# A change to a kernel

A Trainium2 kernel in raw Bass. Each change is traced through the code before it is run; then its result is given, and at the end why.

## The inputs

The reference program's inputs, by name, type and shape:

~~~text
x: float32 [32, 64, 128, 128]
L0_conv_weights1: float32 [64, 64, 20, 20]
~~~

## The kernel

This version passes the check below. Parts that the changes do not touch are left out, as marked.

~~~python
# ... lines 1 to 3 stand in the diff
import numpy as np
FP32 = mybir.dt.float32
FP32R = mybir.dt.float32r
ALU = mybir.AluOpType
ACT = mybir.ActivationFunctionType
AX = mybir.AxisListType
B, C, H, W = 32, 64, 128, 128
MODES = 20
NPIX = H * W
PLANES = B * C
TILE = 128
TILES = PLANES // TILE
CHUNK = 16
CHUNKS = TILE // CHUNK
NCHUNK = PLANES // CHUNK
SLOTS = 4
HALF = 8
# ... lines 21 to 35 stand in the diff
T_STEP = 10
STEPS = TILE // HALF
HI_ACT = 7
RIGHT = 66
XSTEPS = SLOTS * CHUNK // HALF
EPS_NORM = 1e-5
EPS_SOBEL = 1e-8
SMALL = ["s1", "diffs", "s2", "mu", "tmp", "arg", "root", "scale", "new1", "new2", "isneg", "ms00", "m2",
         "xy", "var"]
MATS = ["flip", "flip2_neg", "flip_half", "flip2_neghalf", "smooth", "smooth_neg", "diff",
        "ident", "pair", "basis", "ones"]
def load_chunk(eng, buf, x_p, n, sem):
# ... lines 48 to 70 left out
    both = np.zeros((128, 128))
# ... lines 72 to 74 left out
    mats = np.stack([m[k] for k in MATS], 1)
    k2 = np.arange(MODES)
    w = n[:, None]
    second = np.zeros((128, NB, 3, MODES))
    for j in range(MODES + 1):
        late = th * (j + k2[None] * (w + 1))
# ... lines 81 to 90 left out
def build(nc, x, weights, mats_d, first_d, second_d, out):
    x_p = x.rearrange("b c h w -> h (b c) w")
    out_p = out.rearrange("b c h w -> h (b c) w")
    w_i = weights.rearrange("i o a b -> i o (a b)")
    keep = ExitStack()
    with keep:
        def sb(ctx, name, shape, dt=FP32):
            return ctx.enter_context(nc.sbuf_tensor(name, shape, dt))
        def ps(ctx, name, shape):
            words = int(np.prod(shape[1:]))
            flat = ctx.enter_context(nc.psum_tensor(name, [128, -(-words // 512) * 512], FP32))
            letters = "abcd"[:len(shape) - 1]
            sizes = dict(zip(letters, shape[1:]))
            return flat[:, 0:words].rearrange(f"p ({' '.join(letters)}) -> p {' '.join(letters)}", **sizes)
        def sem(name):
            return keep.enter_context(nc.semaphore(name))
        mats = sb(keep, "mats_sb", [128, len(MATS), 128])
        first = sb(keep, "first_sb", [128, PITCH])
        x_all = sb(keep, "xbuf", [128, XSTEPS * HALF * (W + 2)])
        xbuf = x_all[:, 0:SLOTS * CHUNK * W].rearrange("p (s n w) -> p s n w", s=SLOTS, w=W)
        xpad = x_all[:].rearrange("p (s n w) -> p s n w", s=XSTEPS, w=W + 2)
        modes = sb(keep, "modes", [128, TILES, MM])
        rows = sb(keep, "rows", [128, 2, TILES, TILE])
        mean1 = sb(keep, "mean1", [128, TILES])
# ... lines 115 to 130 stand in the diff
    return bass.ds((2 * t + q) * TILE + 4 * r, 4)
# ... lines 132 to 155 stand in the diff
        flips_ready = sem("p1_flips_ready")
        padded = sem("p1_padded")
        pe_first = sem("p1_pe_first")
        pe_mirror = sem("p1_pe_mirror")
        edge_in = sem("p1_edge_in")
        pe_edge = sem("p1_pe_edge")
        pe_second = sem("p1_pe_second")
        first_out = sem("p1_first_out")
# ... lines 164 to 168 left out
        fold_done = sem("p1_fold_done")
        edge_muled = sem("p1_edge_muled")
        edge_summed = sem("p1_edge_summed")
        tile_done = sem("p1_tile_done")
        summed = sem("p1_summed")
        chunk_done = sem("p1_chunk_done")
        stats_pe = sem("p1_stats_pe")
        HALVES = 2 * CHUNKS
# ... lines 177 to 183 left out
        def is_first(i):
            return isinstance(i, int) and i == 0
# ... lines 186 to 190 left out
        def _(sp):
            load_chunk(sp, xbuf[:, 0], x_p, 0, x_in[0])
            sp.dma_start(mats[:], mats_d).then_inc(consts_in, 16)
            sp.dma_start(first[:], first_d).then_inc(consts_in, 16)
            for s in range(1, SLOTS):
                load_chunk(sp, xbuf[:, s], x_p, s, x_in[s])
            sp.dma_start(second[:], second_d).then_inc(second_in, 16)
            with sp.Fori(0, NCHUNK // SLOTS - 1) as j:
# ... lines 199 to 204 stand in the diff
                nc.gpsimd.memset(part[:, :, :, 0:RIGHT:RIGHT - 1].bitcast(FP32), 0.0).then_inc(padded, 1)
            def fold(i, k):
                pool.wait_ge(mirrored, i * HALVES + 2 * k + 4)
                if not (is_first(i) and k < 2):
                    pool.wait_ge(chunk_done, i * CHUNKS + k - 1)
                p = prod[:, k % 2]
                nc.gpsimd.tensor_tensor(folded[:, k % 2], p[:, :, 0:32], p[:, :, 32:64], ALU.add).then_inc(fold_done, 1)
            def tile(i, par):
                for k in range(CHUNKS):
                    for g in range(2):
                        pool.wait_ge(hi_ready, i * HALVES + 2 * k + g + 1)
                        nc.gpsimd.tensor_tensor(x_lo[:, g, :, 1:65],
                                                xbuf[:, k % SLOTS, HALF * g:HALF * (g + 1), 64:],
                                                x_hi[:, g, :, 1:65].bitcast(FP32), ALU.subtract).then_inc(lo_ready, 1)
# ... lines 219 to 225 left out
        def _(pe):
# ... lines 227 to 233 left out
            def second_axis(i, par, k):
# ... lines 235 to 237 left out
                edge = 2 * SPLIT
                for t in range(per_chunk * k, min(per_chunk * (k + 1), NB)):
                    j = t if t <= MODES else t - MODES
                    lo, hi = max(2 * j - 1, 0), min(2 * j + 2, 2 * MODES)
                    for bank, (a, b) in enumerate(((lo, min(hi, edge)), (max(lo, edge), hi))):
# ... lines 243 to 245 left out
                        for c in range(2):
                            side = slice(64 * c, 64 * (c + 1))
                            mm = nc.tensor.matmul(
# ... lines 249 to 251 left out
                if k == CHUNKS - 2:
                    mm.then_inc(pe_second, 1)
            def edges(i, par):
                pe.wait_ge(edge_in, (i + 1) * CHUNKS)
                pe.wait_ge(edge_muled, i + 2)
                for a, flip in enumerate(("flip_half", "flip2_neghalf")):
# ... lines 258 to 263 stand in the diff
                    for c in range(2):
                        side = slice(64 * c, 64 * (c + 1))
                        mm = nc.tensor.matmul(t_ps[g][side, p, :], xbuf[:, k % SLOTS, HALF * g + p, side], first[:],
                                              start=True, stop=True)
                mm.then_inc(pe_first, 1)
            def mirror(i, k, g):
                pe.wait_ge(mirrored, i * HALVES + 2 * k + g + 1)
                pe.wait_ge(lo_ready, i * HALVES + 2 * k + g + 1)
                for n, part in enumerate((x_hi, x_lo)):
                    nc.tensor.matmul(z_ps[g][:], flips[:, 0, :], part[:, g, :, 2:66],
                                     start=n == 0, stop=False)
                    mm = nc.tensor.matmul(z_ps[g][:], flips[:, 1, :], part[:, g, :, 0:64],
                                          start=False, stop=n == 1)
                mm.then_inc(pe_mirror, 1)
            def tile(i, par):
                for k in range(CHUNKS):
                    pe.wait_ge(x_in[k % SLOTS], arrived(i, k))
                    first_axis(i, k, 0)
                    first_axis(i, k, 1)
                    if not is_first(i) and k < CHUNKS - 1:
                        second_axis(i - 1, 1 - par, k)
                    mirror(i, k, 0)
# ... lines 286 to 304 stand in the diff
            act.sem_inc(modes_out, 1)
            def high(i, k, g):
                act.wait_ge(x_in[k % SLOTS], arrived(i, k))
                act.wait_ge(pe_mirror, i * HALVES + 2 * k + g + 1)
                nc.scalar.activation(x_hi[:, g, :, 1:65], xbuf[:, k % SLOTS, HALF * g:HALF * (g + 1), 64:],
                                     ACT.Copy).then_inc(hi_ready, 1)
            def copy_modes(i):
                act.wait_ge(pe_second, i + 3)
                na, nb = SPLIT, MODES - SPLIT
                for dst, which in ((modes, 0), (late, 1)):
# ... lines 315 to 318 left out
                    last = nc.scalar.activation(d[:, na:, :], rb[:, :, which, :], ACT.Copy)
# ... lines 320 to 349 left out
        def _(dve):
# ... lines 351 to 356 left out
            def edges(i, par):
# ... lines 358 to 363 left out
                nc.vector.tensor_reduce(edge_sum[:], edge_prod[:].rearrange("p n b a -> p n (b a)"),
                                        axis=AX.X, op=ALU.add).then_inc(edge_summed, 1)
# ... lines 366 to 373 left out
            def tile(i, par):
                for k in range(CHUNKS):
                    slot = k % SLOTS
                    xs = xbuf[:, slot]
                    for g in range(2):
                        dve.wait_ge(squared, i * HALVES + 2 * k + g + 1)
                        p0 = CHUNK * k + HALF * g
                        nc.vector.tensor_reduce(rows[:, 1, bass.ds(i, 1), p0:p0 + HALF], square[:, g],
                                                axis=AX.X, op=ALU.add).then_inc(summed, 1)
                        dve.wait_ge(pe_mirror, i * HALVES + 2 * k + g + 3)
                        if g == 0 and not (is_first(i) and k < 2):
                            dve.wait_ge(fold_done, i * CHUNKS + k - 1)
                        nc.vector.tensor_tensor(prod[:, k % 2, HALF * g:HALF * (g + 1), 0:64],
                                                xs[:, HALF * g:HALF * (g + 1), 0:64][:, :, ::-1],
                                                z_ps[g][:], ALU.mult).then_inc(mirrored, 1)
                    if k:
                        sums(i, k - 1)
                    elif not is_first(i):
                        sums(i - 1, CHUNKS - 1)
                    if k == 2 and not is_first(i):
                        edges(i - 1, 1 - par)
# ... lines 395 to 523 stand in the diff
            nc.tensor.matmul(pair_ps[:].rearrange("p a t -> p (a t)"), mat("pair"),
                             small[:, n1:n1 + 2, :].rearrange("p a t -> p (a t)"), start=True, stop=True)\
                .then_inc(paired, 1)
            for n in range(2 * TILES // WIDE):
                pe.wait_ge(diag_ready, n + 1)
                if n >= 2:
                    pe.wait_ge(wide_out, n - 1)
                nc.tensor.matmul(wide_ps[n % 2][:], mat("ones"), diag[:, n % 2],
                                 start=True, stop=True).then_inc(widened, 1)
# ... lines 533 to 580 stand in the diff
            done = [0]
            def link(ins):
                done[0] += 1
                ins.then_inc(chain, 1)
                dve.wait_ge(chain, done[0])
            V = nc.vector
            s1, diffs, s2, mu, tmp, arg, root, scale, new1, new2, isneg, ms00, m2, xy, var = (
# ... lines 588 to 605 left out
            dve.sem_inc(scale_ready, 1)
            m = modes[:, 0:DVE_SCALED]
            V.tensor_tensor(m, m, scale[:, 0:DVE_SCALED].unsqueeze(2).to_broadcast([128, DVE_SCALED, MM]), ALU.mult)\
# ... lines 609 to 639 stand in the diff
            inverse_root(2)
            V.tensor_copy(mscale[:, 0, :], scale)
            V.tensor_scalar(mscale[:, 1, :], scale, -1.0, None, ALU.mult)
            link(V.tensor_tensor(ms00, modes[:, :, 0], scale, ALU.mult))
# ... lines 644 to 651 left out
            link(V.tensor_scalar(mean1[:], pair_ps[:, 0, :], 1.0 / (2 * NPIX), None, ALU.mult))
            link(V.tensor_tensor(tmp, mean1[:], mean1[:], ALU.mult))
            link(V.scalar_tensor_tensor(var, pair_ps[:, 1, :], 1.0 / (2 * NPIX), tmp, ALU.mult, ALU.subtract))
            link(V.tensor_scalar(var, var, 0.0, EPS_NORM, ALU.max, ALU.add))
# ... lines 656 to 669 stand in the diff
        coef_t = sb(ctx, "coef_t", [128, 2, TILE, PITCH])
        v_sb = sb(ctx, "v_sb", [128, 2, HALF // 2, W])
        pairs = sb(ctx, "pairs", [128, 2, HALF, W + 2])
# ... lines 673 to 677 left out
        t_ps = v_ps[:, 0]
        y_ps = ps(ctx, "y_ps", [128, 2, HALF // 2, W])
        g_ps = [ps(ctx, f"g_ps{h}", [128, 2, 4, W]) for h in range(2)]
        tile0_ps = [g_ps[0][:, 0], g_ps[0][:, 1], g_ps[1][:, 0], g_ps[1][:, 1], y_ps[:, 0], y_ps[:, 1]]
        stored = [sem(f"p2_stored{s}") for s in range(XSTEPS)]
        setup = sem("p2_setup")
# ... lines 684 to 690 stand in the diff
        coef_ready = sem("p2_coef_ready")
        pe_t = sem("p2_pe_t")
        coef_out = sem("p2_coef_out")
# ... lines 694 to 706 left out
        PSTEPS = 2 * STEPS
# ... lines 708 to 722 left out
        def beyond(i, r):
            return isinstance(i, int) and at(i, r) >= ALL
        def pair_of(i, r):
            return i * (PERIOD // PSTEPS) + r // PSTEPS
        def group(i, r):
# ... lines 728 to 734 stand in the diff
                done = sp.snap(t * PSTEPS + r + 1)
                for q in range(2):
                    sp.wait_ge(finished[q], done)
                    sp.dma_start(out_p[:, planes_of(t, r, q), :], x_of(xpad, r % XSTEPS)[:, 4 * q:4 * q + 4, :])\
                        .then_inc(stored[r % XSTEPS], 16)
            def load_next(t, r):
                count = sp.snap((t * (PSTEPS // XSTEPS) + r // XSTEPS + 1) * 32)
                sp.wait_ge(stored[r % XSTEPS], count)
# ... lines 743 to 755 left out
        def _(pool):
# ... lines 757 to 759 left out
            def neighbours(i, r):
                pool.wait_ge(centred, at(i, r) + 1)
                plane = xpad[:, r % XSTEPS]
                nc.gpsimd.tensor_tensor(pairs[:, r % 2, :, 0:W + 1], plane[:, :, 0:W + 1], plane[:, :, 1:W + 2],
                                        ALU.add).then_inc(paired, 1)
            def low(i, r):
                pool.wait_ge(hi_ready, at(i, r) + 1)
                nc.gpsimd.tensor_tensor(p_lo[:, r % 2, :, 0:W + 1], pairs[:, r % 2, :, 0:W + 1],
                                        p_hi[:, r % 2, :, 0:W + 1].bitcast(FP32), ALU.subtract).then_inc(lo_ready, 1)
            def step(i, r):
                if not beyond(i, r + 1):
                    low(i, r + 1)
                if not beyond(i, r + 3):
                    pool.wait_ge(lo_ready, at(i, r) + 2)
# ... lines 774 to 781 stand in the diff
        @block.tensor
        def _(pe):
            def transposes(i, r, g):
# ... lines 785 to 788 left out
                for j in range(4 * g, min(4 * g + 4, NB)):
                    mm = nc.tensor.transpose(t_ps[:, j - 4 * g, :], coef[:, j].rearrange("p q k -> p (q k)"), mat("ident"))
                mm.then_inc(pe_t, 1)
            def second_axis(i, r, after_group=None):
                if after_group is not None:
                    pe.wait_ge(coef_out, (pair_of(i, r) + 1) * TGRP + after_group + 1)
                if not before(i, r, 1):
                    pe.wait_ge(v_out, at(i, r))
                for m in range(2):
                    p0 = r % PSTEPS * 4 + 2 * m
                    for q in range(2):
                        k = slice(64 * q, 64 * q + NB)
                        mm = nc.tensor.matmul(
# ... lines 802 to 861 left out
        def _(act):
# ... lines 863 to 867 left out
            def copy_v(i, r):
                act.wait_ge(pe_v, at(i, r) + 1)
                if not before(i, r, 2):
                    act.wait_ge(pe_y, at(i, r) - 1)
                nc.scalar.activation(v_sb[:, r % 2].rearrange("p (q m) w -> p q m w", q=2), v_ps[:, :, 0:2],
                                     ACT.Copy).then_inc(v_out, 1)
# ... lines 874 to 879 left out
            def square_down(i, r, h):
                act.wait_ge(pe_down, at(i, r) * 2 + h + 1)
                f = g_ps[h][:, 1].rearrange("p n w -> p (n w)")
# ... lines 883 to 893 stand in the diff
                m = modes[:, bass.ds(2 * t + q, 1), :].rearrange("p t (a b) -> p (t a) b", b=n)
                c0, c1, s1 = slice(0, n), slice(1, n + 1), slice(n + 1, 2 * n + 1)
                plus, minus = (mscale[:, a, bass.ds(2 * t + q, 1)] for a in range(2))
                if part == 0:
                    nc.scalar.activation(coef[:, c0, q, c0], m, ACT.Copy, scale=plus).then_inc(coef_main, 1)
                elif part == 1:
                    nc.scalar.activation(coef[:, n + 1:2 * n, q, n + 1:2 * n], m[:, 1:, 1:], ACT.Copy, scale=minus)
                elif part == 2:
                    nc.scalar.activation(coef[:, s1, q, c1], m, ACT.Copy, scale=minus)
                else:
                    nc.scalar.activation(coef[:, c1, q, s1], m, ACT.Copy, scale=minus).then_inc(coef_ready, 1)
# ... lines 905 to 911 stand in the diff
                act.wait_ge(pe_t, g + 1)
                n = min(4, NB - 4 * g)
# ... lines 914 to 927 stand in the diff
                square_down(i, r, 1)
                n = r % PSTEPS - COEF_STEP
                if 0 <= n < 8 and not beyond(i, r - r % PSTEPS + PSTEPS):
                    if n == 0:
                        act.wait_ge(pe_t, (pair_of(i, r) + 1) * TGRP)
# ... lines 933 to 939 left out
        def _(dve):
# ... lines 941 to 947 left out
            def centre(i, r):
                dve.wait_ge(pe_y, at(i, r) + 1)
                dve.wait_ge(x_in[r % XSTEPS], (i * (PERIOD // XSTEPS) + r // XSTEPS + 1) * 32)
                xs = x_of(xpad, r).rearrange("p (k q) w -> p q k w", q=2)
                V.tensor_tensor(xs, xs, y_ps[:], ALU.add).then_inc(centred, 1)
            def add(i, r, h):
# ... lines 954 to 956 left out
                V.tensor_tensor(f, gx2[:, h], f, ALU.add).then_inc(added, 1)
            def coefficients(part):
                n = MODES
                m = modes[:, 0, :].rearrange("p (a b) -> p a b", b=n)
                c0, c1, s1 = slice(0, n), slice(1, n + 1), slice(n + 1, 2 * n + 1)
                if part == 0:
                    V.tensor_scalar(coef[:, c0, 0, c0], m, mscale[:, 0, 0:1], None, ALU.mult).then_inc(coef_main, 1)
                elif part == 1:
                    V.tensor_scalar(coef[:, n + 1:2 * n, 0, n + 1:2 * n], m[:, 1:, 1:], mscale[:, 1, 0:1], None, ALU.mult)
                elif part == 2:
                    V.tensor_scalar(coef[:, s1, 0, c1], m, mscale[:, 1, 0:1], None, ALU.mult)
                else:
                    V.tensor_scalar(coef[:, c1, 0, s1], m, mscale[:, 1, 0:1], None, ALU.mult)
# ... lines 970 to 984 stand in the diff
                copied = V.tensor_copy(stencil[:, n, :], mat(m))
            copied.then_inc(setup, 1)
            for g in range(0, TGRP, 2):
# ... lines 988 to 1022 left out
~~~

## The check

Each version is built for the chip and then run in the instruction-level simulator with its race detector on. The run must end, and the outputs must be finite and agree with the reference within bounds. A version can fail by a data race, a semaphore race, a deadlock, NaN or inf, wrong values, a read of memory that it has not written, or a refusal by the build. The simulator fills memory that was never written with NaN and refuses most reads of bytes that still belong to an earlier tile. The race detector takes semaphore waits and drains, with what follows from them, as order. Queue order serves between TensorE's matmuls and transposes, except in the row-tile case below; on another engine it does not order a compute instruction's write after an earlier compute instruction's read, whatever the distance. It also counts as data races, when nothing orders them, two engines on one PSUM bank and 32-partition quadrant, reads included; two matmuls from different row tiles of one tiling mode into one bank and quadrant; and two Pool instructions in which different Q7 cores both read or both write the same 16 partitions, the cores being counted from each operand's start partition. A wait on an engine's compute instruction covers its earlier compute instructions. Most reads of SBUF or PSUM bytes last written under another tensor's name are refused, padding included.

## Change 1, to the kernel above

~~~diff
--- before.py
+++ after.py
@@ -1,3 +1,4 @@
+import itertools
 from contextlib import ExitStack
 import concourse.bass as bass
 import concourse.mybir as mybir
@@ -21,15 +22,11 @@
 NB = 2 * MODES + 1
 MM = MODES * MODES
 SPLIT = 12
-OHALF = C // 2
 WCH = 8
-MGRP = 16
-NW = OHALF // WCH
-GROUPS = MM // MGRP
-BGRP = 4
-BATCHES = -(-GROUPS // BGRP)
+PIECES = C // WCH
 DVE_SCALED = 9
-WIDE = 4
+WIDE = 8
+GPL = 2
 PITCH = 64
 TGRP = (NB + 3) // 4
 COEF_STEP = 0
@@ -115,16 +112,23 @@
         corner = sb(keep, "corner", [128, TILES])
         mscale = sb(keep, "mscale", [128, 2, TILES])
         x_in = [sem(f"p2_x_in{s}") for s in range(XSTEPS)]
+        w_in = [sem(f"w_in{n}") for n in range(PIECES)]
         def mat(name):
             return mats[:, MATS.index(name), :]
         mixing = ExitStack()
         with mixing:
             late = sb(mixing, "late", [128, TILES, MM])
             small = sb(mixing, "small", [128, 20, TILES])
-            pass1(nc, sb, ps, sem, mat, x_p, mats, first, xbuf, modes, rows, late, small,
+            with ExitStack() as ctx:
+                bufs = pass1_buffers(sb, ctx)
+            wmix = sb(mixing, "wmix", [128, C, MM])
+            pass1(nc, ps, sem, mat, x_p, w_i, mats, first, xbuf, modes, rows, late, small, bufs, wmix, w_in,
                   mats_d, first_d, second_d)
-            mix(nc, sb, ps, sem, mat, w_i, x_p, xbuf, xpad, modes, rows, late, small, mean1, corner, mscale, x_in)
-        pass2(nc, sb, ps, sem, mat, x_p, out_p, mats, xpad, modes, rows, corner, mscale, x_in)
+            mix(nc, sb, ps, sem, mat, x_p, x_all, xpad, modes, rows, late, small, wmix, w_in, mean1, corner, mscale,
+                x_in)
+        pass2(nc, sb, ps, sem, mat, x_p, out_p, mats, xpad, modes, group_rows(rows), corner, mscale, x_in)
+def group_rows(rows):
+    return rows[:].rearrange("p a t n -> p (a t n)")[:, 0:2 * PLANES // GPL].rearrange("p (a n) -> p a n", a=2)
 def x_of(xpad, r):
     return xpad[:, r % XSTEPS, :, 1:W + 1]
 def planes_of(t, r, q):
@@ -132,24 +136,32 @@
 def load_step(eng, xpad, x_p, t, r, sem):
     for q in range(2):
         eng.dma_start(x_of(xpad, r)[:, 4 * q:4 * q + 4, :], x_p[:, planes_of(t, r, q), :]).then_inc(sem, 16)
-def pass1(nc, sb, ps, sem, mat, x_p, mats, first, xbuf, modes, rows, late, small, mats_d, first_d, second_d):
+def pass1_buffers(sb, ctx):
+    bufs = {"free": sb(ctx, "free", [128, WCH * MM])}
+    bufs["square"] = sb(ctx, "square", [128, 2, HALF, W])
+    bufs["prod"] = sb(ctx, "prod", [128, 2, CHUNK, 64])
+    bufs["x_hi"] = sb(ctx, "m_hi", [128, 2, HALF, RIGHT], FP32R)
+    bufs["x_lo"] = sb(ctx, "m_lo", [128, 2, HALF, RIGHT], FP32R)
+    bufs["flips"] = sb(ctx, "flips", [128, 2, 128], FP32R)
+    bufs["folded"] = sb(ctx, "folded", [128, 2, CHUNK, 32])
+    bufs["edge"] = sb(ctx, "edge", [128, 2, TILE, 2, 2])
+    bufs["edge_prod"] = sb(ctx, "edge_prod", [128, TILE, 2, 2])
+    bufs["edge_sum"] = sb(ctx, "edge_sum", [128, TILE])
+    bufs["tmodes"] = sb(ctx, "tmodes", [128, 2, NB, TILE])
+    bufs["second"] = sb(ctx, "second_sb", [128, NB, 3 * MODES])
+    return bufs
+def pass1(nc, ps, sem, mat, x_p, w_i, mats, first, xbuf, modes, rows, late, small, bufs, wmix, w_in,
+          mats_d, first_d, second_d):
     ctx = ExitStack()
     with ctx:
-        second = sb(ctx, "second_sb", [128, NB, 3 * MODES])
-        tmodes = sb(ctx, "tmodes", [128, 2, NB, TILE])
-        x_hi = sb(ctx, "m_hi", [128, 2, HALF, RIGHT], FP32R)
-        x_lo = sb(ctx, "m_lo", [128, 2, HALF, RIGHT], FP32R)
-        flips = sb(ctx, "flips", [128, 2, 128], FP32R)
-        prod = sb(ctx, "prod", [128, 2, CHUNK, 64])
-        folded = sb(ctx, "folded", [128, 2, CHUNK, 32])
-        edge = sb(ctx, "edge", [128, 2, TILE, 2, 2])
-        edge_prod = sb(ctx, "edge_prod", [128, TILE, 2, 2])
-        edge_sum = sb(ctx, "edge_sum", [128, TILE])
-        square = sb(ctx, "square", [128, 2, HALF, W])
+        square, prod, x_hi, x_lo, flips, folded, edge, edge_prod, edge_sum, tmodes, second = (
+            bufs[n] for n in ("square", "prod", "x_hi", "x_lo", "flips", "folded", "edge", "edge_prod", "edge_sum",
+                              "tmodes", "second"))
         t_ps = [ps(ctx, f"t_ps{g}", [128, HALF, PITCH]) for g in range(2)]
         z_ps = [ps(ctx, f"z_ps{g}", [128, HALF, 64]) for g in range(2)]
         edge_ps = ps(ctx, "edge_ps", [128, 2, TILE, 2])
         r_ps = [ps(ctx, f"r_ps{g}", [128, 512]) for g in range(2)]
+        stat_ps = ps(ctx, "stat_ps", [128, 2, TILES])
         consts_in = sem("consts_in")
         second_in = sem("second_in")
         x_in = [sem(f"p1_x_in{s}") for s in range(SLOTS)]
@@ -199,6 +211,22 @@
                 for s in range(SLOTS):
                     sp.wait_ge(mirrored, (j * SLOTS + s + 1) * 2 + 2)
                     load_chunk(sp, xbuf[:, s], x_p, j * SLOTS + s + SLOTS, x_in[s])
+            def weights(n):
+                o = slice(n * WCH, (n + 1) * WCH)
+                sp.dma_start(wmix[0:C, o], w_i[:, o, :]).then_inc(w_in[n], 16)
+            weights(0)
+            sp.wait_ge(pe_second, TILES + 1)
+            weights(4)
+            sp.wait_ge(summed, TILES * HALVES + 2)
+            sp.wait_ge(fold_done, TILES * CHUNKS)
+            sp.wait_ge(pe_mirror, TILES * HALVES + 2)
+            weights(1)
+            weights(2)
+            sp.wait_ge(tile_done, TILES)
+            weights(3)
+            sp.wait_ge(pe_second, TILES + 2)
+            for n in range(5, PIECES):
+                weights(n)
         @block.gpsimd
         def _(pool):
             for part in (x_hi, x_lo):
@@ -258,6 +286,12 @@
                     mm = nc.tensor.matmul(edge_ps[:, a], mat(flip), edge[:, par, :, :, a],
                                           start=a == 0, stop=True, skip_group_check=True)
                 mm.then_inc(pe_edge, 1)
+            def stats(i):
+                pe.wait_ge(tile_done, i + 1)
+                for a in range(2):
+                    mm = nc.tensor.matmul(stat_ps[:, a, i:i + 1], rows[:, a, i, :], mat("ones")[:, 0:1],
+                                          start=True, stop=True, skip_group_check=True)
+                mm.then_inc(stats_pe, 1)
             def first_axis(i, k, g):
                 pe.wait_ge(first_out, i * HALVES + 2 * k + g + 1)
                 for p in range(HALF):
@@ -286,19 +320,14 @@
                     mirror(i, k, 1)
                     if k == 1 and not is_first(i):
                         edges(i - 1, 1 - par)
+                    if k == 5 and not is_first(i):
+                        stats(i - 1)
             for i in range(TILES):
                 tile(i, i % 2)
             edges(TILES - 1, 1)
-            pe.wait_ge(first_out, TILES * HALVES + 2)
-            for t in range(TILES):
-                if t == TILES - 1:
-                    pe.wait_ge(tile_done, TILES)
-                for a in range(2):
-                    mm = nc.tensor.matmul(t_ps[0][:, a, t:t + 1], rows[:, a, t, :], mat("ones")[:, 0:1],
-                                          start=True, stop=True, skip_group_check=True)
-            mm.then_inc(stats_pe, 1)
             for k in range(CHUNKS - 1):
                 second_axis(TILES - 1, 1, k)
+            stats(TILES - 1)
         @block.scalar
         def _(act):
             act.sem_inc(first_out, 2)
@@ -395,129 +424,166 @@
             over_tiles(dve, tile)
             sums(TILES - 1, CHUNKS - 1)
             edges(TILES - 1, 1)
-            dve.wait_ge(stats_pe, 1)
+            dve.wait_ge(stats_pe, TILES)
             for a, name in enumerate(("diffs", "s2")):
-                nc.vector.tensor_copy(small[:, SMALL.index(name), :], t_ps[0][:, a, 0:TILES])
-def mirror_pieces():
-    n = MODES
-    return [((slice(0, 1), slice(0, 1)), (slice(0, 1), slice(0, 1))),
-            ((slice(0, 1), slice(1, n)), (slice(0, 1), slice(n - 1, 0, -1))),
-            ((slice(1, n), slice(0, 1)), (slice(n - 1, 0, -1), slice(0, 1))),
-            ((slice(1, n), slice(1, n)), (slice(n - 1, 0, -1), slice(n - 1, 0, -1)))]
-def mix(nc, sb, ps, sem, mat, w_i, x_p, xbuf, xpad, modes, rows, late, small, mean1, corner, mscale, x_in):
+                nc.vector.tensor_copy(small[:, SMALL.index(name), :], stat_ps[:, a])
+def halves():
+    n, h = MODES, MODES // 2
+    return [((slice(1, h), slice(0, 1)), (slice(n - 1, h, -1), slice(0, 1))),
+            ((slice(1, h), slice(1, n)), (slice(n - 1, h, -1), slice(n - 1, 0, -1))),
+            ((slice(0, h + 1, h), slice(1, h)), (slice(0, h + 1, h), slice(n - 1, h, -1)))]
+def mix(nc, sb, ps, sem, mat, x_p, x_all, xpad, modes, rows, late, small, wmix, w_in, mean1, corner, mscale, x_in):
     ctx = ExitStack()
     with ctx:
-        xmix = sb(ctx, "xmix", [128, TILES, 2, MM])
-        wmix = sb(ctx, "wmix", [128, OHALF, MM])
-        partial = sb(ctx, "partial", [128, 2, BATCHES, TILES])
+        H = MODES // 2
+        NEAR = 8
+        BANKS = 4
+        partial = sb(ctx, "partial", [128, 2, 8, TILES])
         pair_ps = ps(ctx, "pair_ps", [128, 2, TILES])
-        mix_ps = [ps(ctx, f"mix_ps{g}", [128, MGRP, B]) for g in range(4)]
-        wide_ps = [ps(ctx, f"wide_ps{g}", [128, WIDE, 128]) for g in range(2)]
+        mix_ps = [ps(ctx, f"mix_ps{g}", [128, 16, 2, TILES]) for g in range(BANKS)]
+        wide_ps = [ps(ctx, f"wide_ps{g}", [128, WIDE, TILE // GPL]) for g in range(2)]
         chain = sem("m_chain")
         sums_ready = sem("m_sums_ready")
         paired = sem("m_paired")
         root_in = sem("m_root_in")
         rooted = sem("m_rooted")
-        w_low_in = sem("m_w_low_in")
-        w_raw_in = [sem(f"m_w_raw_in{s}") for s in range(2)]
-        w_flipped = sem("m_w_flipped")
+        doubled = sem("m_doubled")
+        pool_doubled = sem("m_pool_doubled")
         scale_ready = sem("m_scale_ready")
         scaled = sem("m_scaled")
         act_scaled = sem("m_act_scaled")
+        differences = sem("m_differences")
         parted_dve = sem("m_parted_dve")
         parted_pool = sem("m_parted_pool")
+        parted_act = sem("m_parted_act")
         mixed = sem("m_mixed")
         act_out = sem("m_act_out")
         dve_out = sem("m_dve_out")
         m_squared = sem("m_m_squared")
         m_late = sem("m_m_late")
         reduced = sem("m_reduced")
+        reduced_late = sem("m_reduced_late")
         diag_ready = sem("m_diag_ready")
         widened = sem("m_widened")
         wide_out = sem("m_wide_out")
-        raw = xbuf[:].rearrange("p s n w -> p s (n w)")
-        batch_buf = rows[:].rearrange("p a t n -> p (a t n)").rearrange("p (a b n) -> p a b n", a=2, b=2)
-        diag = xmix[:, 0:2, :, :].rearrange("p t q m -> p t (q m)")[:, :, 0:WIDE * 128]\
-            .rearrange("p t (v n) -> p t v n", n=128)
+        spare = rows[:].rearrange("p a t n -> p (a t n)")
+        near = x_all[:, 0:3 * TILES * NEAR * MODES].rearrange("p (v t a b) -> p v t a b", v=3, t=TILES, b=MODES)
+        row9 = spare[:, 0:960].rearrange("p (v t b) -> p v t b", v=3, t=TILES)
+        own_rows = spare[:, 960:1824].rearrange("p (v t a b) -> p v t a b", v=3, t=TILES, a=2)
+        own = spare[:, 1824:1888].rearrange("p (t a b) -> p t a b", a=2, b=2)
+        squares = spare[:, 1888:1888 + TILES * 120].rearrange("p (t m) -> p t m", t=TILES)
+        diag = late[:].rearrange("p t m -> p (t m)")[:, 0:2 * 512].rearrange("p (g t n) -> p g t n", g=2, t=WIDE)
+        grid = modes[:].rearrange("p t (a b) -> p t a b", b=MODES)
+        def operands(a, b):
+            if a in (0, H):
+                return own_rows[:, :, :, a // H, b - 1]
+            return near[:, :, :, a - 1, b] if a <= NEAR else row9[:, :, :, b]
+        groups = [[(a, b) for a in range(3 * r + 1, 3 * r + 4) for b in range(5 * c, 5 * c + 5)]
+                  for r in range(3) for c in range(4)] + [[(a, b) for b in range(1, H)] for a in (0, H)]
+        RECTS = 12
+        GROUPS = len(groups)
+        batches = [((3 * r + 1, 17 - 3 * r), 3, 4 * r + 3) for r in range(3)] + [((0, H), 1, GROUPS - 1)]
         block = ctx.enter_context(nc.Block())
-        def staged(s):
-            return raw[C:128, 2 * s:2 * s + 2, :].rearrange("p s n -> p (s n)")[:, 0:WCH * MM]
-        def mixed_pieces(n):
-            c, g = divmod(n, GROUPS)
-            src = mix_ps[n % 4][OHALF * c:OHALF * (c + 1)].rearrange("o m (t q) -> o q t m", q=2)
-            for q in range(2):
-                p = C * q + OHALF * c
-                yield modes[p:p + OHALF, :, g * MGRP:(g + 1) * MGRP], src[:, q]
-        def part(eng, upper, q):
-            src = modes[C * q:C * (q + 1)].rearrange("p t (a b) -> p t a b", b=MODES)
-            dst = xmix[C * upper:C * (upper + 1), :, q, :].rearrange("p t (a b) -> p t a b", b=MODES)
-            for d, m in mirror_pieces():
-                last = eng.tensor_tensor(dst[:, :, d[0], d[1]], src[:, :, d[0], d[1]], src[:, :, m[0], m[1]],
-                                         (ALU.add, ALU.subtract)[upper])
-            return last
-        def batch(b):
-            g1 = min(BGRP * (b + 1), GROUPS)
-            return slice(BGRP * b * MGRP, g1 * MGRP), GROUPS + g1 - 1
-        def batch_view(kind, b):
-            m, _ = batch(b)
-            n = m.stop - m.start
-            return batch_buf[:, kind, b % 2, 0:TILES * n].rearrange("p (t m) -> p t m", m=n)
+        def evictions(n):
+            src = mix_ps[n % BANKS]
+            if n < RECTS:
+                r, c = divmod(n, 4)
+                a, b = 3 * r + 1, 5 * c
+                rect = src[:, 0:15].rearrange("p (a b) v t -> p v t a b", b=5)
+                yield grid[:, :, a:a + 3, b:b + 5], rect[:, 0]
+                b0 = max(b, 1)
+                yield grid[:, :, 18 - a:21 - a, 16 - b:21 - b0], rect[:, 1, :, ::-1, b0 - b:][:, :, :, ::-1]
+                if b == 0:
+                    yield grid[:, :, 18 - a:21 - a, 0], rect[:, 1, :, ::-1, 0]
+            else:
+                a = (n - RECTS) * H
+                pairs = src[:, 0:H - 1].rearrange("p m v t -> p v t m")
+                yield grid[:, :, a, 1:H], pairs[:, 0]
+                yield grid[:, :, a, H + 1:], pairs[:, 1, :, ::-1]
+                yield grid[:, :, a, 0:H + 1:H], src[:, H - 1:H + 1, 0].rearrange("p m t -> p t m")
+        def evicted(eng, n):
+            eng.wait_ge(act_out, n // 2 + 1)
+            if n:
+                eng.wait_ge(dve_out, (n + 1) // 2)
+        def double(eng_copy, n):
+            o = slice(n * WCH, (n + 1) * WCH)
+            return eng_copy(wmix[C:128, o], wmix[0:C, o])
+        def act_copy(dst, src):
+            return nc.scalar.activation(dst, src, ACT.Copy)
         @block.sync
         def _(sp):
-            def raw_piece(n):
-                if n >= 2:
-                    sp.wait_ge(w_flipped, n - 1)
-                sp.dma_start(staged(n % 2).rearrange("p (o m) -> p o m", m=MM),
-                             w_i[:, n * WCH:(n + 1) * WCH, :]).then_inc(w_raw_in[n % 2], 16)
-            def low_piece(n):
-                q = n % NW
-                sp.dma_start(wmix[0:C, q * WCH:(q + 1) * WCH], w_i[:, n * WCH:(n + 1) * WCH, :])\
-                    .then_inc(w_low_in, 16)
-            for n in range(NW):
-                raw_piece(n)
-                low_piece(n)
-            raw_piece(NW)
-            raw_piece(NW + 1)
             sp.wait_ge(mixed, GROUPS)
-            for n in range(NW, 2 * NW):
-                if n >= NW + 2:
-                    raw_piece(n)
-                low_piece(n)
-            sp.wait_ge(w_flipped, 2 * NW)
             for slot in range(XSTEPS):
                 load_step(sp, xpad, x_p, 0, slot, x_in[slot])
         @block.gpsimd
         def _(pool):
+            P = nc.gpsimd
+            def copy(n):
+                pool.wait_ge(w_in[n], 16)
+                double(P.tensor_copy, n).then_inc(pool_doubled, 1)
+            copy(4)
+            copy(2)
+            pool.wait_ge(pool_doubled, 2)
             pool.wait_ge(scaled, 1)
             pool.wait_ge(act_scaled, 1)
-            part(nc.gpsimd, 1, 0).then_inc(parted_pool, 1)
-            for b in range(BATCHES):
-                m, last = batch(b)
-                pool.wait_ge(act_out, last // 2 + 1)
-                pool.wait_ge(dve_out, (last + 1) // 2)
-                if b >= 2:
-                    pool.wait_ge(reduced, b - 1)
-                nc.gpsimd.tensor_tensor(batch_view(1, b), modes[:, :, m], late[:, :, m], ALU.mult)\
-                    .then_inc(m_late, 1)
+            (c0, m0), (c1, m1), (c2, m2) = halves()
+            for v, minus in ((0, False), (1, False), (2, True)):
+                op = (ALU.subtract, ALU.add, ALU.subtract)[v]
+                for dst, c, m in ((row9[:, v, :, 0:1].unsqueeze(2), (slice(9, 10), c0[1]), (slice(11, 12), m0[1])),
+                                  (row9[:, v, :, 1:].unsqueeze(2), (slice(9, 10), c1[1]), (slice(11, 12), m1[1])),
+                                  (own_rows[:, v], c2, m2)):
+                    x, y = (grid[:, :, s[0], s[1]] for s in ((m, c) if minus else (c, m)))
+                    P.tensor_tensor(dst, x, y, op)
+            both = grid[:, :, 0:H + 1:H, 0:H + 1:H]
+            P.tensor_tensor(own, both, both, ALU.add).then_inc(parted_pool, 1)
+            pool.wait_ge(parted_pool, 1)
+            copy(3)
+            pool.wait_ge(pool_doubled, 3)
+            for b, (starts, n, last) in enumerate(batches):
+                evicted(pool, last)
+                for a in starts:
+                    k = slice(a * MODES, (a + n) * MODES)
+                    P.tensor_tensor(late[:, :, k], modes[:, :, k], late[:, :, k], ALU.mult).then_inc(m_late, 1)
         @block.tensor
         def _(pe):
             pe.wait_ge(sums_ready, 1)
             nc.tensor.matmul(pair_ps[:, 0, :], mat("pair"), small[:, SMALL.index("s1"), :],
                              start=True, stop=True).then_inc(paired, 1)
+            def product(n, q, j, s):
+                part = slice(C * q, C * (q + 1))
+                a, b = groups[n][j]
+                if s:
+                    a, b = -a % MODES, -b % MODES
+                x = operands(*groups[n][j])[part, 1 - s:3 - s]
+                return nc.tensor.matmul(mix_ps[n % BANKS][part, j], wmix[part, :, a * MODES + b], x,
+                                        start=s == 0, stop=s == 1, skip_group_check=True)
+            def own_product(n, q, j):
+                part = slice(C * q, C * (q + 1))
+                a = (n - RECTS) * H
+                return nc.tensor.matmul(mix_ps[n % BANKS][part, H - 1 + j, 0], wmix[part, :, a * MODES + j * H],
+                                        own[part, :, n - RECTS, j], start=True, stop=True, skip_group_check=True)
+            def items(n):
+                if not 0 <= n < GROUPS:
+                    return []
+                pairs = [(j, s) for j in range(len(groups[n])) for s in range(2)]
+                return pairs + [(j, None) for j in range(2) if n >= RECTS]
+            def run(n, q, item):
+                j, s = item
+                return own_product(n, q, j) if s is None else product(n, q, j, s)
             pe.wait_ge(parted_dve, 1)
             pe.wait_ge(parted_pool, 1)
-            for c in range(2):
-                pe.wait_ge(w_low_in, (c + 1) * NW * 16)
-                pe.wait_ge(w_flipped, (c + 1) * NW)
-                for g in range(GROUPS):
-                    n = c * GROUPS + g
-                    if n >= 4:
-                        pe.wait_ge(act_out if n % 2 == 0 else dve_out, n // 2 - 1)
-                    for m in range(MGRP):
-                        k = g * MGRP + m
-                        mm = nc.tensor.matmul(mix_ps[n % 4][OHALF * c:OHALF * (c + 1), m, :],
-                                              wmix[:, :, k], xmix[:].rearrange("p t q m -> p (t q) m")[:, :, k],
-                                              start=True, stop=True)
+            pe.wait_ge(parted_act, 1)
+            pe.wait_ge(doubled, PIECES - 3)
+            pe.wait_ge(pool_doubled, 3)
+            for n in range(GROUPS + 1):
+                if BANKS <= n < GROUPS:
+                    pe.wait_ge(act_out if n % 2 == 0 else dve_out, (n - BANKS) // 2 + 1)
+                for even, odd in itertools.zip_longest(items(n), items(n - 1)):
+                    if even:
+                        run(n, 0, even)
+                    if odd:
+                        mm = run(n - 1, 1, odd)
+                if n:
                     mm.then_inc(mixed, 1)
             pe.wait_ge(sums_ready, 2)
             n1 = SMALL.index("new1")
@@ -533,48 +599,47 @@
         @block.scalar
         def _(act):
             arg, root, scale = (small[:, SMALL.index(n), :] for n in ("arg", "root", "scale"))
-            def mirror_weights(n):
-                act.wait_ge(w_raw_in[n % 2], 16 * (n // 2 + 1))
-                q = n % NW
-                dst = wmix[C:128, q * WCH:(q + 1) * WCH, :].rearrange("p o (a b) -> p o a b", b=MODES)
-                src = staged(n % 2).rearrange("p (o a b) -> p o a b", a=MODES, b=MODES)
-                for d, s in mirror_pieces():
-                    cp = nc.scalar.activation(dst[:, :, d[0], d[1]], src[:, :, s[0], s[1]], ACT.Copy)
-                cp.then_inc(w_flipped, 1)
+            def copy(n):
+                act.wait_ge(w_in[n], 16)
+                double(act_copy, n).then_inc(doubled, 1)
+            copy(0)
             act.wait_ge(root_in, 1)
             nc.scalar.activation(root, arg, ACT.Sqrt, scale=4.0 * NPIX).then_inc(rooted, 1)
             act.wait_ge(scale_ready, 1)
             for t in range(DVE_SCALED, TILES):
                 scaling = nc.scalar.activation(modes[:, t, :], modes[:, t, :], ACT.Copy, scale=scale[:, t:t + 1])
             scaling.then_inc(act_scaled, 1)
-            for n in range(NW):
-                mirror_weights(n)
-            act.wait_ge(parted_dve, 1)
-            act.wait_ge(parted_pool, 1)
-            for n in range(0, 2 * GROUPS, 2):
-                if n == GROUPS + 1:
-                    act.wait_ge(mixed, GROUPS)
-                    for piece in range(NW, 2 * NW):
-                        mirror_weights(piece)
+            copy(1)
+            act.wait_ge(differences, 1)
+            nc.scalar.activation(near[:, 2].rearrange("p t a b -> p t (a b)"),
+                                 near[:, 0].rearrange("p t a b -> p t (a b)"), ACT.Copy, scale=-1.0)\
+                .then_inc(parted_act, 1)
+            copy(6)
+            todo = 0
+            for n in range(0, GROUPS, 2):
                 act.wait_ge(mixed, n + 1)
-                for dst, src in mixed_pieces(n):
+                for dst, src in evictions(n):
                     cp = nc.scalar.activation(dst, src, ACT.Copy)
                 cp.then_inc(act_out, 1)
-                for b in range(BATCHES):
-                    m, last = batch(b)
-                    if last // 2 * 2 != n:
-                        continue
-                    act.wait_ge(act_out, n // 2 + 1)
-                    act.wait_ge(dve_out, (last + 1) // 2)
-                    if b >= 2:
-                        act.wait_ge(reduced, b - 1)
-                    nc.scalar.activation(batch_view(0, b), modes[:, :, m], ACT.Square).then_inc(m_squared, 1)
+                while todo < len(batches) and (batches[todo][2] < n or n == GROUPS - 2):
+                    starts, rows_n, last = batches[todo]
+                    evicted(act, last)
+                    if todo:
+                        act.wait_ge(reduced, todo)
+                    for h, a in enumerate(starts):
+                        m = rows_n * MODES
+                        sq = nc.scalar.activation(squares[:, :, h * m:(h + 1) * m],
+                                                  modes[:, :, a * MODES:a * MODES + m], ACT.Square)
+                    sq.then_inc(m_squared, 1)
+                    todo += 1
             act.wait_ge(root_in, 2)
             nc.scalar.activation(root, arg, ACT.Sqrt, scale=float(NPIX) ** 3).then_inc(rooted, 1)
+            out = group_rows(rows)
+            per = WIDE * TILE // GPL
             for n in range(2 * TILES // WIDE):
                 act.wait_ge(widened, n + 1)
-                t0 = n * WIDE % TILES
-                nc.scalar.activation(rows[:, n * WIDE // TILES, t0:t0 + WIDE, :], wide_ps[n % 2][:],
+                a, h = divmod(n, TILES // WIDE)
+                nc.scalar.activation(out[:, a, h * per:(h + 1) * per], wide_ps[n % 2][:].rearrange("p t n -> p (t n)"),
                                      ACT.Copy).then_inc(wide_out, 1)
         @block.vector
         def _(dve):
@@ -609,31 +674,39 @@
                 .then_inc(scaled, 1)
             dve.wait_ge(scaled, 1)
             dve.wait_ge(act_scaled, 1)
-            part(V, 0, 0)
-            part(V, 0, 1)
-            part(V, 1, 1).then_inc(parted_dve, 1)
-            dve.wait_ge(parted_pool, 1)
-            dve.wait_ge(parted_dve, 1)
+            for v, op in ((0, ALU.subtract), (1, ALU.add)):
+                for c, m in halves()[:2]:
+                    cut = slice(0, NEAR)
+                    last = V.tensor_tensor(near[:, v, :, cut, c[1]], grid[:, :, c[0], c[1]][:, :, cut],
+                                           grid[:, :, m[0], m[1]][:, :, cut], op)
+                last.then_inc((differences, parted_dve)[v], 1)
+            for n in (5, 7):
+                dve.wait_ge(w_in[n], 16)
+                double(V.tensor_copy, n).then_inc(doubled, 1)
             def reduce_batch(b):
+                starts, n, _ = batches[b]
                 dve.wait_ge(m_squared, b + 1)
-                V.tensor_reduce(partial[:, 0, b, :], batch_view(0, b), axis=AX.X, op=ALU.add)
-                dve.wait_ge(m_late, b + 1)
-                V.tensor_reduce(partial[:, 1, b, :], batch_view(1, b), axis=AX.X, op=ALU.add)\
+                V.tensor_reduce(partial[:, 0, b, :], squares[:, :, 0:2 * n * MODES], axis=AX.X, op=ALU.add)\
                     .then_inc(reduced, 1)
+                for h, a in enumerate(starts):
+                    dve.wait_ge(m_late, 2 * b + h + 1)
+                    V.tensor_reduce(partial[:, 1, 2 * b + h, :], late[:, :, a * MODES:(a + n) * MODES],
+                                    axis=AX.X, op=ALU.add).then_inc(reduced_late, 1)
             todo = 0
-            for n in range(1, 2 * GROUPS, 2):
+            for n in range(1, GROUPS, 2):
                 dve.wait_ge(mixed, n + 1)
-                for dst, src in mixed_pieces(n):
+                for dst, src in evictions(n):
                     cp = V.tensor_copy(dst, src)
                 cp.then_inc(dve_out, 1)
-                if todo < BATCHES and n >= batch(todo)[1] + 3:
+                if todo < len(batches) - 1 and n >= batches[todo][2] + 4:
                     reduce_batch(todo)
                     todo += 1
-            for b in range(todo, BATCHES):
+            for b in range(todo, len(batches)):
                 reduce_batch(b)
-            dve.wait_ge(reduced, BATCHES)
+            dve.wait_ge(reduced, len(batches))
+            dve.wait_ge(reduced_late, 2 * len(batches))
             link(V.tensor_tensor(tmp, modes[:, :, 0], modes[:, :, 0], ALU.mult))
-            link(V.tensor_reduce(m2, partial[:, 0].rearrange("p b t -> p t b"), axis=AX.X, op=ALU.add))
+            link(V.tensor_reduce(m2, partial[:, 0, 0:len(batches)].rearrange("p b t -> p t b"), axis=AX.X, op=ALU.add))
             link(V.tensor_reduce(xy, partial[:, 1].rearrange("p b t -> p t b"), axis=AX.X, op=ALU.add))
             link(V.scalar_tensor_tensor(m2, tmp, 0.5, m2, ALU.mult, ALU.add))
             link(V.tensor_copy(arg, m2))
@@ -656,14 +729,14 @@
             link(V.reciprocal(var, var))
             link(V.tensor_tensor(corner[:], ms00, mean1[:], ALU.subtract))
             for n in range(2 * TILES // WIDE):
-                t0 = n * WIDE % TILES
-                value = (var if n * WIDE < TILES else mean1[:])[:, t0:t0 + WIDE]
+                a, h = divmod(n, TILES // WIDE)
+                value = (var, mean1[:])[a][:, h * WIDE:(h + 1) * WIDE]
                 if n >= 2:
                     dve.wait_ge(widened, n - 1)
-                V.tensor_tensor(diag[:, n % 2], mat("ident").unsqueeze(1).to_broadcast([128, WIDE, 128]),
-                                value.unsqueeze(2).to_broadcast([128, WIDE, 128]), ALU.mult)\
-                    .then_inc(diag_ready, 1)
-def pass2(nc, sb, ps, sem, mat, x_p, out_p, mats, xpad, modes, rows, corner, mscale, x_in):
+                shape = [128, WIDE, TILE // GPL]
+                V.tensor_tensor(diag[:, n % 2], mat("ident")[:, 0:128:GPL].unsqueeze(1).to_broadcast(shape),
+                                value.unsqueeze(2).to_broadcast(shape), ALU.mult).then_inc(diag_ready, 1)
+def pass2(nc, sb, ps, sem, mat, x_p, out_p, mats, xpad, modes, groups, corner, mscale, x_in):
     ctx = ExitStack()
     with ctx:
         coef = sb(ctx, "coef", [128, NB, 2, PITCH])
@@ -684,7 +757,6 @@
         cleared = sem("p2_cleared")
         padded = sem("p2_padded")
         paired = sem("p2_paired")
-        coef_zero = sem("p2_coef_zero")
         tile0_out = sem("p2_tile0_out")
         tile0_act = sem("p2_tile0_act")
         coef_main = sem("p2_coef_main")
@@ -728,7 +800,7 @@
             g = r % PSTEPS - T_STEP
             return g if 0 <= g < TGRP and not beyond(i, r - r % PSTEPS + PSTEPS) else None
         def group_planes(i, r, q, k):
-            return (pair_of(i, r) * 2 + q) * TILE + r % PSTEPS * 4 + 2 * k
+            return (pair_of(i, r) * 2 + q) * (TILE // GPL) + r % PSTEPS * 2 + k
         @block.sync
         def _(sp):
             def store(t, r):
@@ -774,8 +846,8 @@
                     neighbours(i, r + 3)
             pool.wait_ge(padded, 1)
             neighbours(0, 0)
+            low(0, 0)
             neighbours(0, 1)
-            low(0, 0)
             pool.wait_ge(lo_ready, 1)
             neighbours(0, 2)
             over_steps(pool, step)
@@ -883,11 +955,10 @@
                 nc.scalar.activation(f, f, ACT.Square).then_inc(squared_down, 1)
             def roots(i, r, h):
                 act.wait_ge(added, at(i, r) * 2 + h + 1)
-                inv_var = rows[:, 0].rearrange("p t n -> p (t n)")
                 for k in range(2):
                     f = g_ps[h][:, 1, 2 * k:2 * k + 2]
                     a = nc.scalar.activation(f, f, ACT.Sqrt, bias=EPS_SOBEL,
-                                             scale=inv_var[:, bass.ds(group_planes(i, r, h, k), 1)])
+                                             scale=groups[:, 0, bass.ds(group_planes(i, r, h, k), 1)])
                 a.then_inc(rooted, 1)
             def coefficients(t, part, q):
                 n = MODES
@@ -905,7 +976,6 @@
             def corners(t):
                 act.wait_ge(coef_main, t * 2 + 2)
                 nc.scalar.activation(coef[:, 0, :, 0], corner[:, bass.ds(2 * t, 2)], ACT.Copy).then_inc(coef_ready, 1)
-            act.wait_ge(coef_zero, 1)
             for part in range(4):
                 coefficients(0, part, 1)
             for g in range(1, TGRP, 2):
@@ -914,14 +984,15 @@
                 nc.scalar.activation(coef_t[:, 0, :, 4 * g:4 * g + n].rearrange("k p j -> k j p"),
                                      tile0_ps[g % len(tile0_ps)][:, 0:n, :], ACT.Copy).then_inc(tile0_act, 1)
             act.wait_ge(setup, 1)
-            for u in range(4):
+            for u in range(3):
                 copy_v(0, u)
             high(0, 0)
+            copy_v(0, 3)
             def step(i, r):
+                if not beyond(i, r + 4):
+                    copy_v(i, r + 4)
                 if not beyond(i, r + 1):
                     high(i, r + 1)
-                if not beyond(i, r + 4):
-                    copy_v(i, r + 4)
                 square_across(i, r, 0)
                 square_across(i, r, 1)
                 square_down(i, r, 0)
@@ -970,15 +1041,16 @@
                     dve.wait_ge(coef_main, 2)
                     V.tensor_copy(coef[:, 0, :, 0], corner[:, 0:2]).then_inc(coef_ready, 1)
             def finish(i, r, h):
-                mean = rows[:, 1].rearrange("p t n -> p (t n)")
                 dve.wait_ge(rooted, at(i, r) * 2 + h + 1)
                 for k in range(2):
                     xs = x_of(xpad, r)[:, 4 * h + 2 * k:4 * h + 2 * k + 2, :]
-                    v = V.scalar_tensor_tensor(xs, xs, mean[:, bass.ds(group_planes(i, r, h, k), 1)],
+                    v = V.scalar_tensor_tensor(xs, xs, groups[:, 1, bass.ds(group_planes(i, r, h, k), 1)],
                                                g_ps[h][:, 1, 2 * k:2 * k + 2], ALU.add, ALU.add)
                 v.then_inc(finished[h], 1)
-            V.memset(coef[:], 0.0).then_inc(coef_zero, 1)
-            dve.wait_ge(coef_zero, 1)
+            n = MODES
+            for js, ks in ((slice(0, n + 1), n), (0, slice(n + 1, NB)), (n, slice(0, n)),
+                           (slice(n + 1, NB), 0), (slice(n + 1, 2 * n), 2 * n), (2 * n, slice(n + 1, NB))):
+                V.memset(coef[:, js, :, ks], 0.0)
             for part in range(4):
                 coefficients(part)
             for n, m in enumerate(("smooth", "smooth_neg", "diff")):
~~~

### Trace

1. Hunks in order.
 - Constants: `PIECES` = 8, `WIDE` = 8, `GPL` = 2.
 - `build`: `w_in` semaphores; `wmix` [128,64,400] laid over the released pass 1 buffers; `group_rows`.
 - `pass1`: buffers passed in; new bank `stat_ps`; SP `weights(n)`; PE `stats(i)`; the `stats_pe` wait becomes TILES.
 - `mix`: operands `near`, `row9`, `own_rows`, `own`; 14 groups over four banks; copies counted by `doubled` and `pool_doubled`; new evictions, batches and 64-wide diagonals.
 - `pass2`: `coef_zero` removed, six small memsets replace `memset(coef[:])`, group indices halved, issue order altered on Pool and ACT.

2. Space. Kept: 5632+256+33280+25600+16384+64+64+128 = 81408. With `late` 25600, `small` 1280, `wmix` 102400 and `partial` 1024 the sum is 211712 bytes. The Trainium skill's SBUF page gives about 208 KiB usable, 212992 bytes. It fits, 128 bytes above the earlier mix (51200+51200+896 for its three). PSUM in pass 1 is 2+2+1+2+1 = 8 banks; mix uses 1+4+2 = 7.

3. Do early weight loads hit live buffers? Assuming stacked placement, offsets are: `free` 0, `square` 12800, `prod` 20992, `x_hi` 29184, `x_lo` 33408, `flips` 37632, `folded` 38656, `edge` 42752, `edge_prod` 46848, `edge_sum` 48896, `tmodes` 49408, `second` 91392, end 101232. Piece n covers 12800n onward.
 - Piece 0 meets only `free`.
 - Piece 4 is 51200 to 64000, inside the first `tmodes` half (to 70400). `act.wait_ge(pe_second, i + 3)` implies a starting count of 2, so `TILES + 1` means tile 14 is finished, the last user of parity 0.
 - Pieces 1 and 2 follow `summed`, `fold_done` and `pe_mirror`, which cover `square`, `prod`, `x_hi`, `x_lo` and `flips`.
 - Piece 3 follows `tile_done`; its increment is in left-out lines, but the old PE read of `rows` rested on the same count.
 - Pieces 5 to 7 follow `pe_second` at `TILES + 2`, the last read of `tmodes` and `second`.

4. Statistics. `stats(i - 1)` sits at k = 5, after PE's edges at k = 1 and DVE's at k = 2, so no visible cycle arises. Sixteen increments match `stats_pe` ≥ 16. Each output column is a single complete group, so clearing the bank's bits loses nothing.

5. Pool core order. `copy(4)` and `copy(2)` write partitions 64 to 127 from cores 0 to 3, while full-width instructions use cores 4 to 7 there. Waits `pool_doubled` 2, `parted_pool` 1 and `pool_doubled` 3 stand at every later switch. Against pass 1's last fold, the question is whether the block end orders engines. The old SP wrote `staged(0)` in `xbuf` with no wait at the start of mix and passed, which needs such an order.

6. Arithmetic of mixing. Let S = x(k)+x(-k), D = x(k)-x(-k). Operands are (D, S, -D). `s=0` multiplies w(k) by (S, -D), `s=1` multiplies w(-k) by (D, S). The columns are w(k)S+w(-k)D and w(-k)S-w(k)D, the old formula at k and -k. Self-paired modes use 2x. Group 0 has a 1..3, b 0..4; its partners go to rows 17..19, columns 16..19 and 0. Group 11 has a 7..9, b 15..19, with partners in rows 11..13, columns 1..5. Groups 12 and 13 fill rows 0 and 10.

7. PE banks. q = 0 and q = 1 are different row tiles, but write partitions 0..63 and 64..127, so no bank and quadrant is shared. Each `start` of `product` is followed by its accumulating matmul on the same tile. At n = 4, `act_out` ≥ 1 frees bank 0; n = 5 needs `dve_out` ≥ 1; n = 13 needs `dve_out` ≥ 5, group 9. `mixed` is incremented once for each n = 1..14, on q = 1 of n-1, after q = 0 in the preceding trip.

8. Batch deadlock? ACT squares batch 0 at n = 4, DVE reduces it after n = 7, ACT reaches batch 1 at n = 8 needing `reduced` 1. DVE reduces batch 1 after n = 11. At n = 12 ACT needs `dve_out` 6 and `reduced` 2, both available; batch 3 needs `dve_out` 7 and `reduced` 3, which DVE supplies after n = 13. `m_late` reaches 8, matching `2 * b + h + 1`. No cycle. Whether left-out lines 644 to 651 read `late`, now overwritten, cannot be seen.

9. Diagonals: four trips, 8×64 = 512 columns, one bank. Output index t·64 + n/2 matches `group_planes` with its factor `TILE // GPL`.

10. Removed `coef_zero`: can DVE memsets now collide with ACT's unguarded writes for q = 1? With n = 20, parts write [0:20]×[0:20], [21:40]×[21:40], [21:41]×[1:21], [1:21]×[21:41]. Memsets write (0..20, 20), (0, 21..40), (20, 0..19), (21..40, 0), (21..39, 40), (40, 21..40). These are disjoint and together fill exactly 41×41. No race there.

11. Is 41×41 all that is read? `coef = sb(ctx, "coef", [128, NB, 2, PITCH])` has PITCH = 64, so columns 41..63 of each q exist. The old `V.memset(coef[:], 0.0)` filled them; the largest end among the new memsets and parts is `NB` = 41. The corner writes touch only element (0, 0).
 The reader is `nc.tensor.transpose(t_ps[:, j - 4 * g, :], coef[:, j].rearrange("p q k -> p (q k)"), mat("ident"))`: all 128 columns, including 41..63 and 105..127. For tile 0 the transposes are left out, but ACT copies `tile0_ps[...][:, 0:n, :]` on all 128 partitions, which implies the same width; the printed line runs for later pairs in any case.

12. What lies in that padding? The `mixing` stack is closed, so under stacked allocation `coef` (20992 bytes) begins where `late` (25600 bytes) began. Those bytes were last written as `late`, by the Pool products or the diagonals. The check refuses most reads under another name, padding included. second_axis later takes only `slice(64 * q, 64 * q + NB)`, but the transpose itself reads the padding. No printed line fills it; a padding fill in left-out code would have been redundant beside the old full memset.

13. Weighing: loads, mixing and waits close on the printed code. The one fault is certain on every schedule: the first coefficient transposes in pass 2 read columns 41..63 that nothing wrote as `coef`. The forecast is a refusal for stale or unwritten bytes, ahead of any output comparison.

Verdict before the run: it reads memory that it has not written, or goes out of bounds (chance of passing: 5 in 100).

### Result

The version passed the check. It also gave the right result on a Trainium2 chip.

## Why change 1 passed

A near version failed with a data race:

~~~text
RaceCondition: Serialization hazard (Pool instruction with Q7 core 0 writing SBUF partitions 64-79 then Pool instruction with Q7 core 4 writing SBUF partitions 64-79): the earlier instruction is Pool instruction #393 and engine Pool is only synchronized with Pool instructions through #391 when the current instruction issues; two Q7 cores both reading, or both writing, the same 16 SBUF partitions at the same time can corrupt data and hang the Pool engine (seen on trn2 hardware). Make the Pool engine wait for the earlier instruction's completion before it issues the current one.
Earlier instruction:
[cut]
~~~

From that version to this one:

~~~diff
--- before.py
+++ after.py
@@ -449,4 +449,5 @@
         rooted = sem("m_rooted")
         doubled = sem("m_doubled")
+        pool_doubled = sem("m_pool_doubled")
         scale_ready = sem("m_scale_ready")
         scaled = sem("m_scaled")
@@ -520,7 +521,8 @@
             def copy(n):
                 pool.wait_ge(w_in[n], 16)
-                double(P.tensor_copy, n).then_inc(doubled, 1)
+                double(P.tensor_copy, n).then_inc(pool_doubled, 1)
             copy(4)
             copy(2)
+            pool.wait_ge(pool_doubled, 2)
             pool.wait_ge(scaled, 1)
             pool.wait_ge(act_scaled, 1)
@@ -535,5 +537,7 @@
             both = grid[:, :, 0:H + 1:H, 0:H + 1:H]
             P.tensor_tensor(own, both, both, ALU.add).then_inc(parted_pool, 1)
+            pool.wait_ge(parted_pool, 1)
             copy(3)
+            pool.wait_ge(pool_doubled, 3)
             for b, (starts, n, last) in enumerate(batches):
                 evicted(pool, last)
@@ -570,5 +574,6 @@
             pe.wait_ge(parted_pool, 1)
             pe.wait_ge(parted_act, 1)
-            pe.wait_ge(doubled, PIECES)
+            pe.wait_ge(doubled, PIECES - 3)
+            pe.wait_ge(pool_doubled, 3)
             for n in range(GROUPS + 1):
                 if BANKS <= n < GROUPS:
~~~

The easiest place to break is Pool's queue in the mix. `double` writes `wmix[C:128, o]`, an operand starting at partition 64. Counted from there, core 0 writes 64-79. The differences into `row9` and `own_rows`, and the products into `late`, start at partition 0, so core 4 writes 64-79.

The near version put nothing on Pool's own completion between `copy(2)` and the first `row9` difference; `scaled` and `act_scaled` count other engines. Its message, core 0 then core 4 on partitions 64-79, fits that place. The earlier instruction is a copy before the differences, likely `copy(2)`, though #393 is not named. `copy(3)` before the products has the same direction, but there PE's `pe.wait_ge(doubled, PIECES)`, then `mixed` and the `act_out` wait in `evicted`, already gave an order.

Here `pool.wait_ge(pool_doubled, 2)` closes the first switch, `pool.wait_ge(parted_pool, 1)` the reverse one before `copy(3)`, and `pool.wait_ge(pool_doubled, 3)` stands at the last, which PE's waits and `evicted` also order. `pool_doubled` is kept apart from `doubled` here because `doubled` also counts ACT and DVE copies, so a low count on it does not show Pool's copies complete. PE's totals agree: five on `doubled` (pieces 0, 1, 6, 5, 7) and three on `pool_doubled` (4, 2, 3).

The rule is in the check and the message. The Trainium skill's GPSIMD page likewise says that consecutive Pool instructions are no barrier between cores. The near version on a chip: not run.

The trace in hindsight. Steps 12 and 13 went wrong. Step 11 rightly saw that the new memsets and parts stop at `NB` = 41 and that the transpose reads `coef[:, j].rearrange("p q k -> p (q k)")`, 128 columns. Step 12 then argued that a fill elsewhere "would have been redundant", and step 13 called the fault "certain on every schedule". Redundancy is no evidence of absence.

The pass shows that no refused read occurs there. The question was open: the check refuses most reads under another name, not all. An open question does not support a 5 per cent chance. The passing version does not have the fault claimed.

Step 5 found the deciding place and closed it correctly with the three waits, but step 13 did not rank it as the riskiest. Step 3 omits that piece 3 (38400 to 51200) also meets `tmodes` from 49408 and the end of `flips`; the earlier `pe_second` and `pe_mirror` waits cover both. The other counts agree on recounting.

To carry over. When Pool work moves within a block between operands starting at partition 64 and at partition 0, check at each switch for an explicit drain or for a wait that covers Pool's own completion, on a semaphore that other engines do not raise or through a count that cannot be reached without Pool's increment. When a whole-buffer memset is cut down, treat padding that no printed line fills as an open question, not a certain fault.
